# Attention over image and text tokens with a top-2 expert feed-forward

A Trainium2 kernel in raw Bass, and a series of changes to it. Each change is traced through the code, then its result is given.

A host-side planner builds one list, `ORDER`, and every engine walks it, taking the stages that belong to it: layer norms, bf16-split queries and keys, scores, exponentials, values, projection and routing. Expert weights are cut into 24 chunks, three per expert: the sync engine loads a chunk into `wts`, the scalar engine forms the high part (`whi`, counted by `s_whi`) and Pool subtracts it to form the low part (`low_part`, counted by `s_wlo`). After `ORDER`, 42 slot tiles of 128 token rows run with experts chosen at run time: Pool gathers rows into the two halves of `mx_in`, the tensor engine runs `slot_T`, `up`, `hidden_T` and `down`, and Pool adds the results into `out`. All ordering between engines is by explicit semaphores, and PSUM is shared through three ring banks, `psS` and `psO`.

## The inputs

The reference program's inputs, by name, type and shape:

~~~text
x: float32 [4, 3, 96, 96]
txt: float32 [4, 512, 192]
L0_tok_W: float32 [192, 768]
L0_tok_b: float32 [192]
L0_tok_class_token: float32 [1, 192]
L0_tok_pos_embedding: float32 [37, 192]
L0_attn_w_qkv: float32 [192, 576]
L0_attn_b_qkv: float32 [576]
L0_attn_w_out: float32 [192, 192]
L0_attn_b_out: float32 [192]
L0_attn_w_mem: float32 [192, 192]
L0_attn_b_mem: float32 [192]
L0_attn_memory: float32 [1, 64, 192]
L0_ffn_router_w: float32 [8, 192]
L0_ffn_w1: float32 [8, 192, 768]
L0_ffn_w2: float32 [8, 768, 192]
~~~

## The kernel

This version passes the check below. Parts that the changes do not touch are left out, as marked.

~~~python
from contextlib import ExitStack
import concourse.bass as bass
from concourse import mybir
from concourse.alu_op_type import AluOpType as ALU
F32 = mybir.dt.float32
BF16 = mybir.dt.bfloat16
U32 = mybir.dt.uint32
I32 = mybir.dt.int32
F32R = mybir.dt.float32r
ACT = mybir.ActivationFunctionType
AX = mybir.AxisListType.X
P = 128
B = 4
D = 192
DL = D - P
H, HD = 12, 16
NPATCH = 36
NIMG = NPATCH + 1
NTXT = 512
T = NIMG + NTXT
TT = 5
NT = B * TT
PD = 768
PC = PD // P
MEM = 64
GH = 4
G = H // GH
KQ = 6 * HD
KM = KQ + 4
KEYS = 5 * P
SIDE = 64
MROW = 32
QC = 183
NC = T // QC
VW = 32
NE, DFF, TOPK = 8, 768, 2
FC = DFF // P
SLOT_TILES = (B * T * TOPK + NE * (P - 1)) // P
EXP_TILES = (B * T + P - 1) // P
EPS = 1e-5
NROWS = B * T + P
HOTS = 10
STEP = 1.5 * P * 2.0 ** 23
SW = 1152
Q_PARTS, K_PARTS = (0, 0, 0, 1, 1, 2), (0, 1, 2, 0, 1, 0)
QKC = 2 * D // P
CHUNKS_OF = ((0, 2), (2, 3))
R = 3
PB = 4
C_ID, C_TRI, C_ONE = 0, P, 2 * P
C_PREF = 3 * P
C_TAU = C_PREF + NE
C_K = C_TAU + SLOT_TILES
C_VALID = C_K + EXP_TILES
C_SEL = C_VALID + NT
C_ROW = C_SEL + NIMG
C_EMPTY = C_ROW + 2 * NT
C_COL = C_EMPTY + 1
C_N = C_COL + P
def rows_of(t):
    return P if t < TT - 1 else NIMG
WEIGHTS = ("w1a", "w1b", "w2")
CHUNKS = [(e, w) for e in range(NE) for w in WEIGHTS]
A_HIGH, A_LOW, B_BOTH, W2 = 0, DFF, 2 * DFF, 3 * DFF
EW = W2 + FC * 2 * D
EARLY = 11
EARLY_DFF = 3 * 3
LEAD = 16
PHASE = 0.42
WORK = {"xT": 0.3, "qk": 1.3, "v": 0.7, "split": 0.75, "stack": 0.5, "max": 0.8, "norm": 0.8, "attT": 0.3, "proj": 1.4,
        "rstd": 2.0, "ln2": 0.3, "ln2T": 0.3, "router": 0.4, "whi": 2.0, "wload": 0.5}
LAG = 0.21
MODE = 0.11
SPAN = {"img": 2.3, "xT": 0.25, "qk": 1.46, "v": 0.74, "maxT": 0.46, "norm": 0.34, "attT": 0.25, "proj": 0.70, "ln2T": 0.25,
        "router": 0.34, "score": 0.325}
PULL = 0.1
AHEAD = 24.0
def span(s):
    if s[0] == "stack":
        return (0.40, 0.22)[s[2]]
    if s[0] == "max":
        return ((0.22 if s[3] < GH else 0.24) if s[2] < TT - 1 else (0.33 if s[3] < 2 else 0.30))
    if s[0] == "value":
        return 0.34 * (2 if s[1] % TT == TT - 1 else 1)
    return SPAN.get(s[0])
def needs(s):
    kind, i = s[0], s[1]
    batch = G * NC * TT
    if kind == "ln1":
# ... lines 90 to 103 left out
        return [("swapped", i)] + ([("score", (i - 1) * batch - 1)] if i >= 2 else [])
    if kind == "first":
        return [("moments", NT - 1)]
    if kind == "max":
        return [("loaded", i)]
    if kind == "negmax":
        return [("max", i, TT - 1, 2)] + ([("maxT", i - 2)] if i >= 2 else [])
    if kind == "maxT":
        return [("negmax", i)]
    if kind == "score":
        return (([("exp", i - 2)] if i >= 2 else []) + ([("value", i - PB)] if i >= PB else []) +
                ([("offset", i // (NC * TT))] if i % (NC * TT) == 0 else []))
    if kind == "value":
        return [("exp", i)] + ([("keep", i // TT - 1)] if i % TT == 0 and i else [])
    if kind == "keep":
        b = i // (G * NC)
        return [("value", i * TT + TT - 1)] + ([("att", (b - 1) * TT - 1)] if b >= 2 else [])
    if kind == "norm":
        return [("keep", (i // TT + 1) * G * NC - 1)] + ([("turned", i - 2)] if i >= 2 and s[2] else [])
    if kind == "wload":
        return [("value", (B - 1) * batch - 1), ("load", B - 1, G - 1)] + ([("att", (B - 1) * TT - 1)] if i >= EARLY_DFF else [])
    if kind == "whi":
        return [("landed", i)]
    before = {"attT": "att", "proj": "attT", "ln2": "rstd", "ln2T": "ln2", "router": "ln2T"}
    if kind == "rstd":
        return [("proj", i * TT + TT - 1)]
    if kind == "ln2":
        return [("rstd", i // TT)]
    return [(before[kind], i)] if kind in before else []
class Clocks:
    def __init__(self):
        self.now = dict.fromkeys(("PE", "DVE", "ACT", "POOL", "SP"), 0.0)
        self.free, self.jobs, self.columns = [0.0] * R, 0, False
        self.at = {("refined", 0): 0.0}
    def on(self, engine, cost, ready=0.0):
        self.now[engine] = max(self.now[engine], ready) + cost
        return self.now[engine]
    def ready(self, s):
        when = 0.0
        for k in needs(s):
            if k not in self.at:
                return None
            if not (s[0] == "score" and k[0] == "value"):
                when = max(when, self.at[k])
        return when
    def idle(self, s):
        when, i = self.ready(s), s[1]
        if when is None:
            return None
        if span(s) is None:
            engine = "POOL" if s[0] == "split" and i >= TT else {"keep": "ACT", "whi": "ACT", "swap": "SP", "load": "SP", "wload": "SP"}.get(s[0], "DVE")
            return max(0.0, when - max(self.now[engine], self.now["PE"]))
        if s[0] not in ("score", "value"):
            when = max(when, self.free[self.jobs % R])
        return max(0.0, when - self.now["PE"]) + (MODE if (s[0] == "value") != self.columns else 0.0)
    def issue(self, s):
        kind, i, at, on = s[0], s[1], self.at, self.on
        when, end, done = self.ready(s), None, None
        if span(s) is not None:
            ring = kind not in ("score", "value")
            if ring:
                slot = self.jobs % R
                self.jobs += 1
                when = max(when, self.free[slot])
            end = on("PE", span(s) + (MODE if (kind == "value") != self.columns else 0.0), when) + LAG
            self.columns = kind == "value"
            at[s] = end
        if kind == "img":
            done = on("DVE", 0.4, end)
        elif kind == "moments":
            at[s] = on("DVE", 0.55)
        elif kind == "first":
            a = on("ACT", 3.2, on("DVE", 0.25))
            at[("refined", 1)] = on("DVE", 0.9, a)
        elif kind in ("ln1", "ln2"):
            at[s] = on("DVE", 0.4, when) + 0.05
            if kind == "ln2":
                on("SP", 1.4, at[s])
        elif kind in ("xT", "attT", "ln2T"):
            at[("turned", i)] = end
            done = on("ACT", 0.45, end)
            at[s] = done + 0.1
        elif kind in ("qk", "v"):
            done = at[s] = on("ACT", 0.49 if kind == "qk" else 0.38, end)
        elif kind == "split":
            at[s] = (on("DVE", 0.95, when) if i < TT else on("POOL", 1.8, when)) + 0.08
        elif kind == "stack":
            at[("turned", i, s[2])] = end
            done = at[s] = on("ACT", (0.82, 0.5)[s[2]], max(end, when))
        elif kind == "swap":
            at[s] = on("SP", 0.4, when)
            at[("swapped", i)] = at[s] + 5.0
        elif kind == "load":
            at[s] = on("SP", 5.5, when)
            at[("loaded", i * G + s[2])] = at[s] + 2.3
        elif kind == "max":
            done = on("DVE", 0.61 if s[2] < TT - 1 or s[3] < 2 else 0.4, end) + 0.05
        elif kind == "negmax":
            at[s] = on("DVE", 0.66, when) + 0.08
        elif kind == "maxT":
            done = on("ACT", 1.25, end)
            at[("offset", i)] = on("SP", 2.5, done + 0.1) + 2.1
        elif kind == "score":
            at[("exp", i)] = on("ACT", 0.73, max(end, at.get(("value", i - PB), 0.0))) + 0.08
        elif kind == "keep":
            at[s] = on("ACT", 0.47, when) + 0.08
        elif kind == "norm":
            done = on("DVE", 0.6, end)
            if s[2]:
                at[("att", i)] = on("DVE", 0.38) + 0.05
        elif kind == "proj":
            done = on("DVE", 0.36, end) + 0.05
            at[s] = on("DVE", 0.65)
        elif kind == "rstd":
            at[s] = on("DVE", 0.9, on("ACT", 3.2, on("DVE", 0.25)))
        elif kind == "router":
            done = on("DVE", 0.2, end)
        elif kind == "whi":
            on("ACT", (0.81, 1.62, 1.15)[i % 3], when)
        elif kind == "wload":
            at[("landed", i)] = on("SP", 0.5, when) + 5.0
        if done is not None and span(s) is not None and kind not in ("score", "value"):
            self.free[slot] = done
        at.setdefault(s, when)
def plan():
    front = lambda b: [("ln1", b * TT), ("ln1", b * TT + 1), ("xT", b * TT)] + [s for t in range(TT + 1) for s in (
        ([("ln1", b * TT + t + 2)] if t + 2 < TT else []) +
        ([("xT", b * TT + t + 1)] if t + 1 < TT else []) +
        ([("qk", b * TT + t), ("v", b * TT + t)] + [("split", b * TT + t, x) for x in range(2)] if t < TT else []) +
        ([("stack", b * TT + t - 1, x) for x in range(2)] if 1 <= t else []))] + [("swap", b)]
    maxima = lambda g: [("max", g, t, j) for t in range(TT) for j in range(GH + 1 if t < TT - 1 else 3)] + [("negmax", g)]
    merge = lambda b: [s for t in range(TT + 2) for s in (
        ([("norm", b * TT + t, l) for l in range(2)] if t < TT else []) +
        ([("attT", b * TT + t - 1)] if 1 <= t <= TT else []) +
        ([("proj", b * TT + t - 2)] if 2 <= t else []))]
    gate = lambda b: [("rstd", b)] + [s for t in range(TT + 2) for s in (
        ([("ln2", b * TT + t)] if t < TT else []) +
        ([("ln2T", b * TT + t - 1)] if 1 <= t <= TT else []) +
        ([("router", b * TT + t - 2)] if 2 <= t else []))]
    units, NG = TT * NC, B * G
    scores, values, images, maxes, rest, loads, weights = streams = [[] for _ in range(7)]
    def spread(stream, stages, start, end):
        cost = [WORK.get(s[0], 0.1) for s in stages]
        done = 0.0
        for s, c in zip(stages, cost):
            stream.append((start + (end - start) * (done + c / 2) / sum(cost), s))
            done += c
    for n in range(NG * units):
        k = n % TT
        scores.append((n - 1.0, ("score", n)))
        values.append((n - k + (2.0 if k < 2 else 5.0), ("value", n)))
        if k == TT - 1:
            values.append((n + 1.0, ("keep", n // TT)))
    spread(rest, front(0), -40.0, -20.0)
    loads += [(-20.0 + j, ("load", 0, j)) for j in range(G)]
    spread(images, [s for b in range(1, B) for s in [("img", b)] + [("moments", b * TT + t) for t in range(TT)]] +
           [("first", 1)], -20.0, -12.0)
    spread(maxes, maxima(0) + [("maxT", 0)], -12.0, -1.0)
    for g in range(1, NG):
        spread(maxes, maxima(g), units * (g - 2 + PHASE), units * (g - 1 + PHASE))
        maxes.append((units * (g - 1 + PHASE) + 1.5, ("maxT", g)))
    maxes.sort(key=lambda z: z[0])
    for b in range(B):
        at = b * G * units
        if b + 1 < B:
            spread(rest, front(b + 1), at, at + units * (1 + PHASE) - LEAD)
            loads += [(at + units * (1 + PHASE) - LEAD + 3.0 * j, ("load", b + 1, j)) for j in range(G)]
        if b > 0:
            spread(rest, merge(b - 1) + gate(b - 1), at + (units * (1 + PHASE) - LEAD if b + 1 < B else 0), at + G * units)
    early = [("wload", k) for k in range(EARLY_DFF)] + [("whi", k) for k in range(EARLY_DFF)]
    spread(weights, early, (NG - G) * units + 1, (NG - 1) * units)
    spread(weights, [("wload", k) for k in range(EARLY_DFF, EARLY)] + [("whi", k) for k in range(EARLY_DFF, EARLY)],
           (NG - 1) * units, NG * units - 4)
    order, clocks, head = [], Clocks(), [0] * len(streams)
    while any(h < len(x) for h, x in zip(head, streams)):
        first = [(x[h][0], n, x[h][1]) for n, (h, x) in enumerate(zip(head, streams)) if h < len(x)]
        due = min(x for x, _, _ in first)
        choice = [(clocks.idle(s) + PULL * (x - due), x, n, s) for x, n, s in first
                  if x <= due + AHEAD and clocks.idle(s) is not None]
        _, _, n, s = min(choice)
        clocks.issue(s)
        order.append(s)
        head[n] += 1
    order += merge(B - 1) + gate(B - 1) + [("gates",)] + [("wload", k) for k in range(EARLY, len(CHUNKS))]
    order += [("whi", k) for k in range(EARLY, len(CHUNKS))]
    return order
ORDER = plan()
JOBS = {"img": "D", "mem": "AA", "memT": "AA", "xT": "A", "qk": "A", "v": "A", "stack": "A", "max": "D",
        "maxT": "A", "norm": "D", "attT": "A", "proj": "D", "ln2T": "A", "router": "D", "rank": "DD"}
def ring_plan():
    place, drains, count = {}, [], {"A": 0, "D": 0}
    for s in [("mem",), ("img", 0), ("memT",)] + ORDER + [("rank",)]:
        for part, who in enumerate(JOBS.get(s[0], "")):
            count[who] += 1
            place[s + (part,)] = len(drains)
            drains.append((who, count[who]))
    return place, drains
PLACE, DRAINS = ring_plan()
def build(nc, a, out):
    ctx = ExitStack()
    sb = lambda name, shape, dt=F32: ctx.enter_context(nc.sbuf_tensor(name, shape, dt))
    sem = lambda name: ctx.enter_context(nc.semaphore(name))
    with ctx:
        cst = sb("cst", [P, C_N])
        ident, tri, ones = cst[:, C_ID:C_ID + P], cst[:, C_TRI:C_TRI + P], cst[:, C_ONE:C_ONE + P]
        identb = sb("identb", [P, P], BF16)
        top = lambda name, shape, dt=F32: nc.sbuf_tensor(name, shape, dt, side="right")
# ... lines 311 to 337 left out
        with ExitStack() as first:
            fsb = lambda name, shape: first.enter_context(nc.sbuf_tensor(name, shape, F32))
# ... lines 340 to 381 left out
        with ExitStack() as attention:
            asb = lambda name, shape, dt=F32: attention.enter_context(nc.sbuf_tensor(name, shape, dt))
# ... lines 384 to 390 left out
                    qkp = asb("qk_parts", [P, 2, 3, 2 * D], BF16)
                    rest = asb("rest", [P, 2 * D])
                    partsT = asb("partsT", [P, QKC, 3, KEYS], BF16)
                    oT = [asb("oT0", [P, G, 2, T])]
            mx = asb("mx", [P, 2, TT, GH])
            mt = asb("mt", [P, 2, TT, GH, 2])
            mp = asb("mp", [P, 2, TT, GH, 4], BF16)
            mrow = asb("mrow", [MROW + 8, T], BF16)
            pr = asb("pr", [P, PB, 2, 2 * QC])
            oT.append(asb("oT1", [P, G, 2, T]))
            rec = asb("rec", [P, 2, G, GH])
            prod = asb("prod", [P, 2, G, GH, HD])
            att = asb("att", [P, 2, D])
        wts = sb("wts", [P, NE, EW], F32R)
        psS = ctx.enter_context(nc.psum_tensor("psS", [P, 2, 2, 512], F32))
        psO = ctx.enter_context(nc.psum_tensor("psO", [P, 512], F32))
        rings = ctx.enter_context(nc.psum_tensor("rings", [P, R, 512], F32))
        ring = [rings[:, i, :] for i in range(R)]
        swap = nc.dram_tensor("parts_transposed", (B, 2 * D, 3, KEYS), BF16, kind="Internal").ap()
        xrow = nc.dram_tensor("normalised", (NROWS, 2 * P), F32, kind="Internal").ap()
        ld_cst, ld_img, ld_first, ld_txt, ld_qkv, ld_mem, ld_out = (sem(n) for n in (
            "ld_cst", "ld_img", "ld_first_txt", "ld_txt", "ld_qkv", "ld_mem", "ld_out"))
        ld_w = [sem(f"ld_weights_up{e}") for e in range(NE)]
        ld_w2 = [sem(f"ld_weights_down{e}") for e in range(NE)]
        s_whi, s_wlo = sem("s_weights_high"), sem("s_weights_low")
        s_hst, s_xst = sem("s_residual_stored"), sem("s_normalised_stored")
        s_ring = sem("s_ring")
        s_dr = {"A": sem("s_drain_act"), "D": sem("s_drain_dve")}
        s_chain = sem("s_chain")
        s_achain = sem("s_achain")
        s_const = sem("s_const")
        s_var, s_r0 = sem("s_var"), sem("s_r0")
        s_xn = sem("s_xn")
        s_split, s_split_pool = sem("s_split"), sem("s_split_pool")
        s_pchain = sem("s_pchain")
        s_memsplit = sem("s_memsplit")
        s_koff, s_koffst = sem("s_koff"), sem("s_koff_placed")
        s_swap = sem("s_swap_stored")
        s_load = [sem(f"s_stacked_group{j}") for j in range(G)]
        s_neg = sem("s_neg")
        s_mrow = sem("s_mrow")
        s_moff = sem("s_moff")
        s_score, s_exp, s_value, s_keep = sem("s_score"), sem("s_exp"), sem("s_value"), sem("s_keep")
        s_att = sem("s_att")
        s_ln2 = sem("s_ln2")
        s_shift, s_p = sem("s_shift"), sem("s_p")
# ... lines 437 to 441 left out
        s_xh = sem("s_slot_xT_high")
        s_x = [sem("s_slot_x_even"), sem("s_slot_x_odd")]
        s_mx, s_mxT = sem("s_slot_xT_ps"), sem("s_slot_xT")
        s_h, s_g, s_hTp = sem("s_hidden"), sem("s_gelu"), sem("s_hiddenT_ps")
        s_hThi, s_hT = sem("s_hiddenT_high"), sem("s_hiddenT")
        s_y, s_ysum, s_ysb = sem("s_y"), sem("s_y_sum"), sem("s_y_sbuf")
        s_acc = sem("s_accumulated")
        W = DFF // 2
        N_CONST = 14
        def bank(key):
            return ring[PLACE[key] % R]
        def job_free(eng, key):
            k = PLACE[key] - R
            if k >= 0:
                who, n = DRAINS[k]
                eng.wait_ge(s_dr[who], n)
        def job_done(eng, key):
            eng.wait_ge(s_ring, PLACE[key] + 1)
        def drained(eng, key):
            who, n = DRAINS[PLACE[key]]
            eng.wait_ge(s_dr[who], n)
        def expert_part(k):
            e, w = CHUNKS[k]
            blocks = wts[:, e, W2:EW].rearrange("p (x l d) -> p x l d", l=2, d=D)
            return {"w1a": (wts[:, e, A_HIGH:A_HIGH + DFF], wts[:, e, A_LOW:A_LOW + DFF]),
                    "w1b": (wts[0:DL, e, B_BOTH:W2], wts[DL:P, e, B_BOTH:W2]),
                    "w2": (blocks[:, :, 0, :], blocks[:, :, 1, :])}[w]
        def split_done(eng, i, step):
            eng.wait_ge(*((s_split, 2 * i + step + 1) if i < TT else (s_split_pool, 2 * (i - TT) + step + 1)))
        block = ctx.enter_context(nc.Block())
        @block.sync
        def _(sp):
            sp.dma_start(cst[:], a["cst"]).then_inc(ld_cst, 16)
            def load(dst, src, done):
                sp.dma_start(dst[0][:], a[src][0:P, :]).then_inc(done, 16)
                sp.dma_start(dst[1][:], a[src][P:P + dst[1].shape[0], :]).then_inc(done, 16)
            def load_text(b, done):
                sp.dma_start(h_all[:, b * TT:b * TT + TT - 1, :],
                             a["txt"][b].rearrange("(t p) d -> p t d", p=P)).then_inc(done, 16)
# ... lines 481 to 496 left out
            for s in ORDER:
# ... lines 498 to 528 left out
                    sp.dma_start(xrow[r:r + n, D:2 * P], xn[0:n, i, P:D]).then_inc(s_xst, 16)
                elif s[0] == "wload":
                    k = s[1]
                    e, w = CHUNKS[k]
                    if k == 0:
                        sp.wait_ge(s_value, (B - 1) * G * NC * TT)
                        split_done(sp, NT - 1, 1)
                        sp.wait_ge(s_swap, 16 * B)
                    elif k == EARLY_DFF:
                        sp.wait_ge(s_att, (B - 1) * TT)
                    elif k == EARLY:
                        sp.wait_ge(s_value, B * G * NC * TT)
                    elif k == 3 * (NE - 2) + 2:
                        job_done(sp, ("attT", NT - 1, 0))
                    raw = expert_part(k)
                    if w == "w1b":
                        for dst in raw:
                            sp.dma_start(dst.bitcast(F32), a["w1"][P:D, e * DFF:(e + 1) * DFF]).then_inc(ld_w[e], 16)
                    elif w == "w1a":
                        sp.dma_start(raw[1].bitcast(F32), a["w1"][0:P, e * DFF:(e + 1) * DFF]).then_inc(ld_w[e], 16)
                    else:
                        sp.dma_start(raw[1].bitcast(F32), a["w2"][:, e * FC * D:(e + 1) * FC * D].rearrange(
                            "p (x d) -> p x d", d=D)).then_inc(ld_w2[e], 16)
        @block.gpsimd
        def _(pool):
            fills = [f for v in val for f in (
                (v[:], 0.0), (v[:, 0:TT - 1, :, HD:HD + 1], 1.0),
                (v[0:NIMG, TT - 1:TT, :, HD:HD + 1], 1.0), (v[MEM:P, TT:TT + 1, :, HD:HD + 1], 1.0))] + [
                     (xT[1][DL:DL + 1, :, :], 1.0), (qk[0:MEM, 0, 0:D], 0.0), (mv[:], 1.0), (mx[:], 0.0),
                     (mt[:], 0.0), (logit[:], 0.0)]
            for k, (dst, v) in enumerate(fills):
                pool.memset(dst, v).then_inc(s_const, 1)
                pool.wait_ge(s_const, k + 1)
            steps = [0]
            def link(ins):
                steps[0] += 1
                ins.then_inc(s_pchain, 1)
                pool.wait_ge(s_pchain, steps[0])
            def low_part(k):
                e, w = CHUNKS[k]
                high, low = expert_part(k)
                pool.wait_ge(s_whi, k + 1)
                if w == "w1b":
                    high = stage[DL:P, e % 2, 0:DFF]
                for x in range(3):
                    part = slice(x * DFF // 3, (x + 1) * DFF // 3) if w != "w2" else slice(x * FC // 3, (x + 1) * FC // 3)
                    at_part = (slice(None), part) if w != "w2" else (slice(None), part, slice(None))
                    ins = pool.tensor_tensor(low[at_part], low[at_part].bitcast(F32), high[at_part], ALU.subtract)
                ins.then_inc(s_wlo, 1)
                pool.wait_ge(s_wlo, k + 1)
            split_done(pool, TT - 1, 1)
            for s in ORDER:
                if s[0] == "split" and s[1] >= TT:
                    _, i, step = s
                    n = rows_of(i % TT)
                    high, middle, low = (qkp[0:n, i % 2, part, :] for part in range(3))
                    if step == 0:
                        drained(pool, ("qk", i, 0))
                        job_done(pool, ("stack", i - 2, 1, 0))
                        link(pool.tensor_copy(high, qk[0:n, i % 2, :]))
                        link(pool.tensor_tensor(rest[0:n, :], qk[0:n, i % 2, :], high, ALU.subtract))
                    else:
                        link(pool.tensor_copy(middle, rest[0:n, :]))
                        link(pool.tensor_tensor(low, rest[0:n, :], middle, ALU.subtract))
                    pool.sem_inc(s_split_pool, 1)
                elif s[0] == "whi":
                    low_part(s[1])
            def gather(i):
                pool.indirect_dma_start(
                    out=mx_in[:, i % 2, :], out_offset=None, in_=xrow,
                    in_offset=bass.IndirectOffsetOnAxis(ap=row[:, i:i + 1], axis=0)).then_inc(s_x[i % 2], 16)
            pool.wait_ge(s_xst, 16 * (2 * NT + 1))
            pool.wait_ge(s_route, 1)
            for i in range(2):
                gather(i)
            for i in range(2, 4):
                pool.wait_ge(s_mx, i - 1)
                gather(i)
            for i in range(SLOT_TILES):
                if i + 4 < SLOT_TILES:
                    pool.wait_ge(s_mx, i + 3)
                    gather(i + 4)
                pool.wait_ge(s_ysb, i + 1)
                if i == 0:
                    pool.wait_ge(s_hst, 16 * (NT + 1))
                else:
                    pool.wait_ge(s_acc, 16 * i)
                pool.indirect_dma_start(
                    out=out, out_offset=bass.IndirectOffsetOnAxis(ap=row[:, i:i + 1], axis=0),
                    in_=yb[:, i % 2, :], in_offset=None, compute_op=ALU.add).then_inc(s_acc, 16)
            pool.wait_ge(s_acc, 16 * SLOT_TILES)
        @block.scalar
        def _(act):
            def power(n0, n1, k):
                act.wait_ge(s_var, k)
                act.activation(lnv[:, n0:n1], ve[:, n0:n1], ACT.Ln).then_inc(s_achain, 1)
                act.wait_ge(s_achain, k)
                act.activation(r0[:, n0:n1], lnv[:, n0:n1], ACT.Exp, scale=-0.5).then_inc(s_r0, 1)
            def transposed(dst, key, buf, n):
                job_done(act, key)
                act.activation(dst[0][:, buf, 0:n], bank(key)[:, 0:n], ACT.Copy)
                act.activation(dst[1][0:DL, buf, 0:n], bank(key)[0:DL, P:P + n], ACT.Copy).then_inc(s_dr["A"], 1)
# ... lines 631 to 643 left out
            def transposed_parts(key, x, n, col):
                c0, c1 = CHUNKS_OF[x]
                job_done(act, key)
                src = bank(key)[:].bitcast(BF16)[:, 0:(c1 - c0) * 3 * P].rearrange("p (x t) -> p x t", t=P)
                dst = partsT[:, c0:c1].rearrange("p c s t -> p (c s) t")
                ins = act.activation(dst[:, :, col:col + n], src[:, :, 0:n], ACT.Copy)
                if n == NIMG:
                    ins = act.activation(dst[:, :, T:KEYS - MEM], src[:, :, 0:KEYS - MEM - T], ACT.Copy)
                ins.then_inc(s_dr["A"], 1)
# ... lines 653 to 655 left out
            for s in ORDER:
# ... lines 657 to 696 left out
                    act.wait_ge(s_score, n + 1)
                    if n >= PB:
                        act.wait_ge(s_value, n - PB + 1)
                    act.activation(pr[:, n % PB], psS[:, n % 2, :, 0:2 * QC], ACT.Exp, scale=HD ** -0.5).then_inc(s_exp, 1)
                elif kind == "keep":
                    c = s[1]
                    g, q = divmod(c, NC)
                    b = g // G
                    act.wait_ge(s_value, (c + 1) * TT)
                    if b >= 2:
                        act.wait_ge(s_att, (b - 1) * TT)
                    act.activation(oT[b % 2][:, g % G, :, q * QC:(q + 1) * QC],
                                   psO[:, 0:2 * QC].rearrange("p (l q) -> p l q", l=2), ACT.Copy).then_inc(s_keep, 1)
                elif kind == "gates":
                    act.wait_ge(s_shift, 2)
                    act.activation(w8b[:], w8[:], ACT.Exp).then_inc(s_p, 1)
                    act.activation(gw[:, 1, :], dd[:], ACT.Exp).then_inc(s_p, 1)
                elif kind == "whi":
                    k = s[1]
                    e, w = CHUNKS[k]
                    high, low = expert_part(k)
                    if w == "w1a":
                        act.wait_ge(ld_w[e], 16 * 3)
                    elif w == "w2":
                        act.wait_ge(ld_w2[e], 16)
                    if w == "w1b":
                        if e >= 2:
                            act.wait_ge(s_wlo, 3 * (e - 2) + 2)
                        act.activation(stage[DL:P, e % 2, 0:DFF], low.bitcast(F32), ACT.Copy)
                        act.activation(high, high.bitcast(F32), ACT.Copy).then_inc(s_whi, 1)
                    else:
                        act.activation(high, low.bitcast(F32), ACT.Copy).then_inc(s_whi, 1)
                elif kind == "rstd":
                    power(s[1] * TT, (s[1] + 1) * TT, s[1] + 3)
            def gelu(i, cur):
                act.wait_ge(s_h, i + 1)
                act.wait_ge(s_hTp, i - 1) if not isinstance(i, int) or i >= 2 else None
                act.activation(hg[:, cur, :].rearrange("p (a f) -> p a f", a=2), psS[:, cur, :, 0:W], ACT.Gelu_apprx_tanh).then_inc(s_g, 1)
            def high(i, cur):
                act.wait_ge(s_hTp, i + 1)
                act.wait_ge(s_y, i - 1) if not isinstance(i, int) or i >= 2 else None
                for half in range(2):
                    act.activation(hTh[:, cur, half * W:(half + 1) * W], ring[1 + half][:, 0:W], ACT.Copy).then_inc(s_hThi, 1)
            def result(i, cur):
                act.wait_ge(s_ysum, i + 1)
                act.wait_ge(s_acc, 16 * i - 16) if not isinstance(i, int) or i >= 2 else None
                act.activation(yb[:, cur, :], ysum[:, cur, :], ACT.Copy, scale=gate_of[:, bass.ds(i, 1)]).then_inc(s_ysb, 1)
            def item(i, cur):
                high(i, cur)
                if isinstance(i, int) and i == 1:
                    act.wait_ge(s_gates, 1)
                if not isinstance(i, int) or i >= 1:
                    result(i - 1, 1 - cur)
                if not isinstance(i, int) or i + 1 < SLOT_TILES:
                    gelu(i + 1, 1 - cur)
# ... lines 752 to 761 left out
        def _(pe):
            def group(dst, pairs, **kw):
                for n, (l, r) in enumerate(pairs):
                    ins = pe.matmul(dst, l, r, start=(n == 0), stop=(n == len(pairs) - 1), **kw)
                return ins
            def transpose2(dst, src, n):
                pe.transpose(dst[:, 0:n], src[:, 0:P], ident[0:n, 0:n])
                return pe.transpose(dst[0:DL, P:P + n], src[:, P:D], ident[0:n, 0:n])
            pe.wait_ge(ld_cst, 16)
            def image(b):
                key = ("img", b, 0)
                job_free(pe, key)
                group(bank(key)[0:NIMG, 0:D], [(cst[0:2, C_SEL:C_SEL + NIMG], clsb[:])] +
                      [(patchT[:, k, b, :], tokw[:, k, :]) for k in range(PC)]).then_inc(s_ring, 1)
# ... lines 776 to 783 left out
            def transpose_parts(key, x, buf, n):
                c0, c1 = CHUNKS_OF[x]
                job_free(pe, key)
                for c in range(c0, c1):
                    for part in range(3):
                        at_col = ((c - c0) * 3 + part) * P
                        ins = pe.transpose(bank(key)[:].bitcast(BF16)[:, at_col:at_col + n],
                                           qkp[0:n, buf, part, c * P:(c + 1) * P], identb[0:n, 0:n])
                ins.then_inc(s_ring, 1)
# ... lines 793 to 921 left out
                    for x in range(2):
                        ins = pe.matmul(psO[:, 0:SLOT_TILES], hot[:, q * HOTS + j, :], sel[:, q % 2, j, x, :],
                                        start=(q + j + x == 0), stop=(q == 2 * NT // HOTS - 1 and j == HOTS - 1 and x == 1))
                ins.then_inc(s_list, 1)
            for q in range(2 * NT // HOTS):
                pe.wait_ge(s_onehot, 2 * NT // HOTS + q + 1)
                for j in range(HOTS):
                    ins = pe.matmul(psO[:, SLOT_TILES:4 * SLOT_TILES], hot[:, q * HOTS + j, :],
                                    sel[:, q % 2, j].rearrange("p c t -> p (c t)"),
                                    start=(q + j == 0), stop=(q == 2 * NT // HOTS - 1 and j == HOTS - 1))
                ins.then_inc(s_list, 1)
            def load_expert(i):
                return pe.value_load(tex[0:1, bass.ds(i, 1)], min_val=0, max_val=NE - 1)
            def slot_T(i, cur, pair, down_next=False):
                pe.wait_ge(s_mxT, 1) if isinstance(i, int) and i == 1 else None
                pe.wait_ge(s_x[cur], 16 * (pair + 1))
                pe.transpose(ring[0][:, 0:P], mx_in[:, cur, 0:P], ident)
                if down_next:
                    pe.wait_ge(s_hT, 2 * i - 3)
                pe.transpose(ring[0][:, P:2 * P], mx_in[:, cur, P:2 * P], ident).then_inc(s_mx, 1)
            def up(i, cur, e):
                pe.wait_ge(s_mxT, i + 1)
                part = lambda off: wts[:, bass.ds(e, 1), off:off + W].rearrange("p o n -> p (o n)")
                for half in range(2):
                    a_high, a_low, b_both = (part(x + half * W) for x in (A_HIGH, A_LOW, B_BOTH))
                    ins = group(psS[:, cur, half, 0:W],
                                [(xh[:, cur, 0:P], a_high), (xl[:, cur, 0:P], a_high), (xh[:, cur, 0:P], a_low),
                                 (xh[:, cur, P:2 * P], b_both), (xl[:, cur, P:2 * P], b_both)])
                ins.then_inc(s_h, 1)
            def hidden_T(i, cur):
                pe.wait_ge(s_g, i + 1)
                for c in range(FC):
                    ins = pe.transpose(ring[1 + c // 3][:, (c % 3) * P:(c % 3 + 1) * P], hg[:, cur, c * P:(c + 1) * P], ident)
                ins.then_inc(s_hTp, 1)
            def down(i, cur, e):
                for c in range(FC):
                    if c == FC // 2:
                        pe.wait_ge(s_hT, 2 * i + 2)
                    rows_c, w0 = slice(c * P, (c + 1) * P), W2 + c * 2 * D
                    wide = (psO[:, 0:2 * D], hTh[:, cur, rows_c], wts[:, bass.ds(e, 1), w0:w0 + 2 * D].rearrange("p o n -> p (o n)"))
                    narrow = (psO[:, 0:D], hTl[:, cur, rows_c], wts[:, bass.ds(e, 1), w0:w0 + D].rearrange("p o n -> p (o n)"))
                    for x in ((wide, narrow) if c == 0 else (narrow, wide)):
                        ins = pe.matmul(*x, start=(c == 0 and x is wide), stop=(c == FC - 1 and x is wide))
                ins.then_inc(s_y, 1)
            pe.wait_ge(s_route, 1)
            pe.wait_ge(s_wlo, len(CHUNKS))
            for c in range(2):
                drained(pe, ("rank", c))
            slot_T(0, 0, 0)
            up(0, 0, load_expert(0))
            slot_T(1, 1, 0)
            hidden_T(0, 0)
            up(1, 1, load_expert(1))
            pe.wait_ge(s_gates, 1)
            with pe.Fori(0, SLOT_TILES // 2 - 1) as pair:
                for u in range(2):
                    i = 2 * pair + u
                    e, e2 = load_expert(i), load_expert(i + 2)
                    slot_T(i + 2, u, pair + 1, True)
                    down(i, u, e)
                    hidden_T(i + 1, 1 - u)
                    up(i + 2, u, e2)
            for i in range(SLOT_TILES - 2, SLOT_TILES):
                e = load_expert(i)
                pe.wait_ge(s_hT, 2 * i + 1)
                down(i, i % 2, e)
                if i == SLOT_TILES - 2:
                    hidden_T(i + 1, 1)
        @block.vector
        def _(dve):
            steps = [0]
            def link(ins):
                steps[0] += 1
                ins.then_inc(s_chain, 1)
                dve.wait_ge(s_chain, steps[0])
            def refine(n0, n1, k):
                v, r, t = ve[:, n0:n1], r0[:, n0:n1], rn[:, n0:n1]
                dve.wait_ge(s_r0, k)
                link(dve.tensor_tensor(t, r, r, ALU.mult))
                link(dve.tensor_tensor(t, t, v, ALU.mult))
                link(dve.tensor_scalar(t, t, -0.5, 1.5, ALU.mult, ALU.add))
                link(dve.tensor_tensor(rstd[:, n0:n1], t, r, ALU.mult))
            def normalise(i):
                n = rows_of(i % TT)
                return dve.tensor_scalar(xn[0:n, i, :], h_all[0:n, i, :], mv[0:n, i, 0:1], rstd[0:n, i:i + 1],
                                         ALU.subtract, ALU.mult)
            def moments(i):
                n = rows_of(i % TT)
                link(dve.bn_stats(stats[0:n, i, :], h_all[0:n, i, :]))
                dve.bn_aggr(mv[0:n, i, :], stats[0:n, i, :]).then_inc(s_chain, 1)
                steps[0] += 1
            def split(step, n, buf):
                high, middle, low = (qkp[0:n, buf, part, :] for part in range(3))
                if step == 0:
                    link(dve.tensor_copy(high, qk[0:n, buf, :]))
                    return dve.tensor_tensor(rest[0:n, :], qk[0:n, buf, :], high, ALU.subtract)
                link(dve.tensor_copy(middle, rest[0:n, :]))
                return dve.tensor_tensor(low, rest[0:n, :], middle, ALU.subtract)
# ... lines 1020 to 1022 left out
            def image(b):
                job_done(dve, ("img", b, 0))
                dve.tensor_tensor(h_all[0:NIMG, b * TT + TT - 1, :], bank(("img", b, 0))[0:NIMG, 0:D], pos[:],
                                  ALU.add).then_inc(s_dr["D"], 1)
                drained(dve, ("img", b, 0))
            def variances(n0, n1):
                dve.wait_ge(s_chain, steps[0])
                dve.tensor_scalar(ve[:, n0:n1], mv[:, n0:n1, 1], EPS, None, ALU.add).then_inc(s_var, 1)
# ... lines 1031 to 1043 left out
            for s in ORDER:
                kind = s[0]
                if kind in ("gates", "wload", "whi", "swap", "load"):
                    continue
                i = s[1]
# ... lines 1049 to 1219 left out
            def slot_T(i, cur):
                dve.wait_ge(s_mx, i + 1)
                dve.wait_ge(s_h, i - 1) if not isinstance(i, int) or i >= 2 else None
                dve.tensor_copy(xh[:, cur, :], ring[0][:, 0:2 * P]).then_inc(s_xh, 1)
                dve.wait_ge(s_xh, i + 1)
                dve.tensor_tensor(xl[:, cur, :], ring[0][:, 0:2 * P], xh[:, cur, :], ALU.subtract).then_inc(s_mxT, 1)
            def low(i, cur):
                for half in range(2):
                    cols = slice(half * W, (half + 1) * W)
                    dve.wait_ge(s_hThi, 2 * i + 1 + half)
                    dve.tensor_tensor(hTl[:, cur, cols], ring[1 + half][:, 0:W], hTh[:, cur, cols],
                                      ALU.subtract).then_inc(s_hT, 1)
            def total(i, cur):
                dve.wait_ge(s_y, i + 1)
                dve.wait_ge(s_ysb, i - 1) if not isinstance(i, int) or i >= 2 else None
                dve.tensor_copy(ysum[:, cur, :], psO[:, D:2 * D]).then_inc(s_half, 1)
                dve.wait_ge(s_half, i + 1)
                dve.tensor_tensor(ysum[:, cur, :], psO[:, 0:D], ysum[:, cur, :], ALU.add).then_inc(s_ysum, 1)
# ... lines 1238 to 1252 left out
def kernel(x, txt, L0_tok_W, L0_tok_b, L0_tok_class_token, L0_tok_pos_embedding, L0_attn_w_qkv, L0_attn_b_qkv,
# ... lines 1254 to 1289 left out
    arrays = {
# ... lines 1291 to 1302 left out
        "w1": f(L0_ffn_w1).transpose(1, 0, 2).reshape(D, NE * DFF),
        "w2": f(L0_ffn_w2).reshape(NE, FC, P, D).transpose(2, 0, 1, 3).reshape(P, NE * FC * D),
    }
    nc = bacc.Bacc("TRN2", target_bir_lowering=False, num_devices=1)
    ins, aps = {}, {}
    for name, v in arrays.items():
        v = np.ascontiguousarray(v)
        ins["in_" + name] = v
        aps[name] = nc.dram_tensor("in_" + name, v.shape, mybir.dt.from_np(v.dtype), kind="ExternalInput").ap()
    out = nc.dram_tensor("out", (NROWS, D), F32, kind="ExternalOutput").ap()
# ... lines 1313 to 1316 left out
~~~

## The check

Each version is built for the chip and then run in the instruction-level simulator with its race detector on. The run must end, and the outputs must be finite and agree with the reference within bounds. A version can fail by a data race (a PSUM bank conflict among them), a semaphore race, a deadlock, NaN or inf, wrong values, a read of memory that it has not written, or a refusal by the build. The simulator fills memory that was never written with NaN and refuses most reads of bytes that still belong to an earlier tile.

## Change 1, to the kernel above

~~~diff
--- before.py
+++ after.py
@@ -941,6 +941,7 @@
                 pe.transpose(ring[0][:, P:2 * P], mx_in[:, cur, P:2 * P], ident).then_inc(s_mx, 1)
             def up(i, cur, e):
                 pe.wait_ge(s_mxT, i + 1)
+                pe.wait_ge(s_wlo, 3 * e + 3)
                 part = lambda off: wts[:, bass.ds(e, 1), off:off + W].rearrange("p o n -> p (o n)")
                 for half in range(2):
                     a_high, a_low, b_both = (part(x + half * W) for x in (A_HIGH, A_LOW, B_BOTH))
@@ -964,7 +965,6 @@
                         ins = pe.matmul(*x, start=(c == 0 and x is wide), stop=(c == FC - 1 and x is wide))
                 ins.then_inc(s_y, 1)
             pe.wait_ge(s_route, 1)
-            pe.wait_ge(s_wlo, len(CHUNKS))
             for c in range(2):
                 drained(pe, ("rank", c))
             slot_T(0, 0, 0)
~~~

The tensor engine's single wait for all of `s_wlo` before the slot tiles is replaced by a wait inside `up` for `3 * e + 3`, where `e` is the expert loaded at run time. Two things are to be checked: whether `s_wlo` at `3 * e + 3` covers every part of `wts` that `up` and `down` read for that expert, and whether `s_wlo` rises in the order of `CHUNKS`.

`CHUNKS` lists `w1a`, `w1b`, `w2` for each expert, so expert `e` owns chunks `3 * e` to `3 * e + 2`. `low_part(k)` starts with `pool.wait_ge(s_whi, k + 1)`, so its increment stands for the high and the low part of chunk k. A count of `3 * e + 3` therefore covers `A_HIGH`, `A_LOW` and `B_BOTH`, which `up` reads, and the `W2` columns, which `down` reads. Slots 0 and 1 have their `up` ahead of the `Fori`; each trip issues `up(i + 2, u, e2)`, reaching slot 41 of 42. Every `down` thus follows its own slot's `up` on one engine, where the Trainium skill's TensorE page keeps matmuls in program order.

The `weights` stream is taken from its head, `whi` 0 to 10, and 11 to 23 are appended. Each `low_part(k)` adds one and waits for `k + 1`, so `s_wlo` climbs in `CHUNKS` order to 24. `load_expert` is bounded by `NE - 1`, so the waits lie between 3 and 24. Pool issues `gather(0)` only after `low_part(23)`, and nothing in `low_part` waits for `up`.

Verdict: it passes the check.

Result: the version passed the check.

## Change 2, on top of change 1

~~~diff
--- before.py
+++ after.py
@@ -64,6 +64,7 @@
 A_HIGH, A_LOW, B_BOTH, W2 = 0, DFF, 2 * DFF, 3 * DFF
 EW = W2 + FC * 2 * D
 EARLY = 11
+BEFORE = 15
 EARLY_DFF = 3 * 3
 LEAD = 16
 PHASE = 0.42
@@ -123,7 +124,7 @@
     if kind == "wload":
         return [("value", (B - 1) * batch - 1), ("load", B - 1, G - 1)] + ([("att", (B - 1) * TT - 1)] if i >= EARLY_DFF else [])
     if kind == "whi":
-        return [("landed", i)]
+        return [("landed", i // 3)]
     before = {"attT": "att", "proj": "attT", "ln2": "rstd", "ln2T": "ln2", "router": "ln2T"}
     if kind == "rstd":
         return [("proj", i * TT + TT - 1)]
@@ -221,7 +222,7 @@
         elif kind == "whi":
             on("ACT", (0.81, 1.62, 1.15)[i % 3], when)
         elif kind == "wload":
-            at[("landed", i)] = on("SP", 0.5, when) + 5.0
+            at[("landed", i // 3)] = on("SP", 0.5, when) + 5.0
         if done is not None and span(s) is not None and kind not in ("score", "value"):
             self.free[slot] = done
         at.setdefault(s, when)
@@ -272,7 +273,7 @@
             spread(rest, merge(b - 1) + gate(b - 1), at + (units * (1 + PHASE) - LEAD if b + 1 < B else 0), at + G * units)
     early = [("wload", k) for k in range(EARLY_DFF)] + [("whi", k) for k in range(EARLY_DFF)]
     spread(weights, early, (NG - G) * units + 1, (NG - 1) * units)
-    spread(weights, [("wload", k) for k in range(EARLY_DFF, EARLY)] + [("whi", k) for k in range(EARLY_DFF, EARLY)],
+    spread(weights, [("wload", k) for k in range(EARLY_DFF, EARLY + 1)] + [("whi", k) for k in range(EARLY_DFF, EARLY)],
            (NG - 1) * units, NG * units - 4)
     order, clocks, head = [], Clocks(), [0] * len(streams)
     while any(h < len(x) for h, x in zip(head, streams)):
@@ -284,7 +285,7 @@
         clocks.issue(s)
         order.append(s)
         head[n] += 1
-    order += merge(B - 1) + gate(B - 1) + [("gates",)] + [("wload", k) for k in range(EARLY, len(CHUNKS))]
+    order += merge(B - 1) + gate(B - 1) + [("gates",)] + [("wload", k) for k in range(EARLY + 1, len(CHUNKS))]
     order += [("whi", k) for k in range(EARLY, len(CHUNKS))]
     return order
 ORDER = plan()
@@ -410,8 +411,7 @@
         xrow = nc.dram_tensor("normalised", (NROWS, 2 * P), F32, kind="Internal").ap()
         ld_cst, ld_img, ld_first, ld_txt, ld_qkv, ld_mem, ld_out = (sem(n) for n in (
             "ld_cst", "ld_img", "ld_first_txt", "ld_txt", "ld_qkv", "ld_mem", "ld_out"))
-        ld_w = [sem(f"ld_weights_up{e}") for e in range(NE)]
-        ld_w2 = [sem(f"ld_weights_down{e}") for e in range(NE)]
+        ld_w = [sem(f"ld_weights{e}") for e in range(NE)]
         s_whi, s_wlo = sem("s_weights_high"), sem("s_weights_low")
         s_hst, s_xst = sem("s_residual_stored"), sem("s_normalised_stored")
         s_ring = sem("s_ring")
@@ -548,7 +548,7 @@
                         sp.dma_start(raw[1].bitcast(F32), a["w1"][0:P, e * DFF:(e + 1) * DFF]).then_inc(ld_w[e], 16)
                     else:
                         sp.dma_start(raw[1].bitcast(F32), a["w2"][:, e * FC * D:(e + 1) * FC * D].rearrange(
-                            "p (x d) -> p x d", d=D)).then_inc(ld_w2[e], 16)
+                            "p (x d) -> p x d", d=D)).then_inc(ld_w[e], 16)
         @block.gpsimd
         def _(pool):
             fills = [f for v in val for f in (
@@ -592,7 +592,9 @@
                         link(pool.tensor_tensor(low, rest[0:n, :], middle, ALU.subtract))
                     pool.sem_inc(s_split_pool, 1)
                 elif s[0] == "whi":
-                    low_part(s[1])
+                    k = s[1]
+                    if k < BEFORE:
+                        low_part(k)
             def gather(i):
                 pool.indirect_dma_start(
                     out=mx_in[:, i % 2, :], out_offset=None, in_=xrow,
@@ -601,10 +603,13 @@
             pool.wait_ge(s_route, 1)
             for i in range(2):
                 gather(i)
-            for i in range(2, 4):
-                pool.wait_ge(s_mx, i - 1)
-                gather(i)
+            for k in range(BEFORE, len(CHUNKS)):
+                low_part(k)
             for i in range(SLOT_TILES):
+                if i == 0:
+                    for x in (2, 3):
+                        pool.wait_ge(s_mx, x - 1)
+                        gather(x)
                 if i + 4 < SLOT_TILES:
                     pool.wait_ge(s_mx, i + 3)
                     gather(i + 4)
@@ -716,9 +721,7 @@
                     e, w = CHUNKS[k]
                     high, low = expert_part(k)
                     if w == "w1a":
-                        act.wait_ge(ld_w[e], 16 * 3)
-                    elif w == "w2":
-                        act.wait_ge(ld_w2[e], 16)
+                        act.wait_ge(ld_w[e], 16 * 4)
                     if w == "w1b":
                         if e >= 2:
                             act.wait_ge(s_wlo, 3 * (e - 2) + 2)
~~~

All loads of an expert now share `ld_w[e]`, the load of chunk `EARLY` moves into the planned stream, and Pool runs `low_part` from `BEFORE` on after two gathers. Two things are to be checked: whether the sync engine's `s_value` wait at `EARLY` can be met while `whi` waits for `ld_w[e]`, and whether the scalar engine's `s_wlo` waits can be met with `low_part` behind `s_route`.

Chunk 9 is `(3, "w1a")`, and its `whi` now waits for `ld_w[3]` at 64. Chunks 9 and 10 bring one and two DMAs, 48 in all; the last 16 come from chunk 11, the `w2` load. That chunk is `EARLY`, so the sync engine first executes `sp.wait_ge(s_value, B * G * NC * TT)`, a wait for all 180 value steps.

`plan` deals the five stages between 165 and 176, `whi` 9 at 170, while the last score has key 178. `needs` ties `wload` to value 134, so the planner takes chunk 11 as landed 5.0 after issue. The scalar engine, a strict FIFO, stops at `whi` 9 with 48 of 64. The exponentials behind it never run, the value steps that need them never count, `s_value` stays below 180, and chunk 11 is never loaded. The circle is closed.

`low_part` from 15 on, with the scalar engine's wait for 17 at chunk 22, stands behind `s_route`, after this point. There too, `low_part(15)` follows `gather(1)` without a wait for its completion.

Verdict: it deadlocks.

Result: the version deadlocked.

~~~text
DeadlockException: Deadlock detected!
simulate(): machine quiescent with 57 timeline(s) still parked — deadlock:
  core 0 I-2165: parked on SemWait { wait: SyncWait { sync_type: semaphore, id: 110, ant_name: Some("ld_weights3"), wait_mode: sem_ge_imm, wait_value: Some(64), wait_reg: None }, receive_overhead_ns: 8 }
  core 0 I-2167: parked on DeviceAcquire { device: Engine { engine: Activation, component: WAIT_STAGE }, role: OTHER, parts: DeviceParts { mask: 65535, mode: 0 } }
  core 0 I-2168: parked on DeviceAcquire { device: Engine { engine: Activation, component: WAIT_STAGE }, role: OTHER, parts: DeviceParts { mask: 65535, mode: 0 } }
  core 0 I-2170: parked on DeviceAcquire { device: Engine { engine: Activation, component: WAIT_STAGE }, role: OTHER, parts: DeviceParts { mask: 65535, mode: 0 } }
[cut]
~~~

## Change 3, on top of change 1

~~~diff
--- before.py
+++ after.py
@@ -64,6 +64,7 @@
 A_HIGH, A_LOW, B_BOTH, W2 = 0, DFF, 2 * DFF, 3 * DFF
 EW = W2 + FC * 2 * D
 EARLY = 11
+BEFORE = 15
 EARLY_DFF = 3 * 3
 LEAD = 16
 PHASE = 0.42
@@ -548,7 +549,7 @@
                         sp.dma_start(raw[1].bitcast(F32), a["w1"][0:P, e * DFF:(e + 1) * DFF]).then_inc(ld_w[e], 16)
                     else:
                         sp.dma_start(raw[1].bitcast(F32), a["w2"][:, e * FC * D:(e + 1) * FC * D].rearrange(
-                            "p (x d) -> p x d", d=D)).then_inc(ld_w2[e], 16)
+                            "p (x d) -> p x d", d=D)).then_inc(ld_w[e], 16)
         @block.gpsimd
         def _(pool):
             fills = [f for v in val for f in (
@@ -592,7 +593,9 @@
                         link(pool.tensor_tensor(low, rest[0:n, :], middle, ALU.subtract))
                     pool.sem_inc(s_split_pool, 1)
                 elif s[0] == "whi":
-                    low_part(s[1])
+                    k = s[1]
+                    if k < BEFORE:
+                        low_part(k)
             def gather(i):
                 pool.indirect_dma_start(
                     out=mx_in[:, i % 2, :], out_offset=None, in_=xrow,
@@ -601,10 +604,15 @@
             pool.wait_ge(s_route, 1)
             for i in range(2):
                 gather(i)
-            for i in range(2, 4):
-                pool.wait_ge(s_mx, i - 1)
-                gather(i)
+            for i in range(2):
+                pool.wait_ge(s_x[i], 16)
+            for k in range(BEFORE, len(CHUNKS)):
+                low_part(k)
             for i in range(SLOT_TILES):
+                if i == 0:
+                    for x in (2, 3):
+                        pool.wait_ge(s_mx, x - 1)
+                        gather(x)
                 if i + 4 < SLOT_TILES:
                     pool.wait_ge(s_mx, i + 3)
                     gather(i + 4)
~~~

The `w2` load now increments `ld_w[e]`, and Pool runs `low_part` for chunks from `BEFORE` on after its first two gathers have landed. Two things are to be checked: whether the deferred `low_part` calls can run without a circular wait through `s_route` and `s_wlo`, and whether `ld_w[e]` and `ld_w2[e]` reach the counts for which `whi` waits, with the loaded bytes in place.

Pool forms chunks 0 to 14 during `ORDER`, so `s_wlo` is 15 ahead of `s_route`. Among the `whi` stages only chunk 22 asks for more, `3 * (7 - 2) + 2 = 17`, and its `whi` is appended after `("gates",)`. The scalar engine's slot work behind it waits for `s_h`, which `up` raises after `pe.wait_ge(s_route, 1)`. This place closes no circle, and the weights are needed much earlier.

For expert 0 the sync engine issues one DMA for `w1a`, two for `w1b` and now one for `w2`, all with `then_inc(ld_w[e], 16)`: 64 in total. No line holds chunk 2 back until `whi` 0 has passed. That stage executes `act.wait_ge(ld_w[e], 16 * 3)`, and 48 can be made up by increments that include those of `w2`. The Trainium skill's DMA page says that DMA completion is not FIFO per issuing engine and that a shared semaphore can be filled by a later DMA. The scalar engine may then copy `A_LOW` before `w1a` has landed.

A second fault follows: the `w2` branch still waits for `ld_w2[e]` at 16, while its load now counts on `ld_w[e]`. That is `whi` 2, behind `whi` 0.

Verdict: it fails with a semaphore race.

Result: the version failed with a semaphore race.

~~~text
SemaphoreRace: Activation (I-2054) waits for semaphore $107 ld_weights_up0 >= 48, which can be met by SP (I-346) (incremented it to 16), SP (I-347) (incremented it to 32), SP (I-348) (incremented it to 48) and also by SP (I-347) (incremented it to 32), SP (I-348) (incremented it to 48), SP (I-349) (incremented it to 64): on hardware the wait may pass after either.
~~~

## Change 4, on top of change 1

~~~diff
--- before.py
+++ after.py
@@ -64,6 +64,7 @@
 A_HIGH, A_LOW, B_BOTH, W2 = 0, DFF, 2 * DFF, 3 * DFF
 EW = W2 + FC * 2 * D
 EARLY = 11
+BEFORE = 15
 EARLY_DFF = 3 * 3
 LEAD = 16
 PHASE = 0.42
@@ -592,7 +593,9 @@
                         link(pool.tensor_tensor(low, rest[0:n, :], middle, ALU.subtract))
                     pool.sem_inc(s_split_pool, 1)
                 elif s[0] == "whi":
-                    low_part(s[1])
+                    k = s[1]
+                    if k < BEFORE:
+                        low_part(k)
             def gather(i):
                 pool.indirect_dma_start(
                     out=mx_in[:, i % 2, :], out_offset=None, in_=xrow,
@@ -601,10 +604,15 @@
             pool.wait_ge(s_route, 1)
             for i in range(2):
                 gather(i)
-            for i in range(2, 4):
-                pool.wait_ge(s_mx, i - 1)
-                gather(i)
+            for i in range(2):
+                pool.wait_ge(s_x[i], 16)
+            for k in range(BEFORE, len(CHUNKS)):
+                low_part(k)
             for i in range(SLOT_TILES):
+                if i == 0:
+                    for x in (2, 3):
+                        pool.wait_ge(s_mx, x - 1)
+                        gather(x)
                 if i + 4 < SLOT_TILES:
                     pool.wait_ge(s_mx, i + 3)
                     gather(i + 4)
~~~

Pool now runs `low_part` for chunks from `BEFORE` on after `s_route` and the landing of the first two gathers, and issues gathers 2 and 3 after that. Two things are to be checked: whether `s_route` can be reached while the scalar engine's `w1b` branch waits for `s_wlo`, and whether the first `slot_T` and `up` calls can proceed without gathers 2 and 3.

Pool forms chunks 0 to 14 during `ORDER`, so `s_wlo` is 15 at `pool.wait_ge(s_route, 1)`. The `w1b` branch asks for 14 at expert 6 and 17 at expert 7, chunk 22. That `whi` is appended after `("gates",)`, so both `s_p` exponentials precede it. The vector engine, which drains `"rank": "DD"`, skips `whi` by `continue`. Behind chunk 22 the scalar engine has chunk 23 and slot functions fed by `s_h`, which `up` raises after the tensor engine's own `s_route` wait. Routing proceeds with the scalar engine parked; then `low_part(15)` and `low_part(16)` supply 17, and the count runs to 24.

`slot_T(0, 0, 0)` and `slot_T(1, 1, 0)` need 16 on `s_x[0]` and `s_x[1]`, which gathers 0 and 1 give. Pool waits for both, so these gathers are complete before the Q7 cores start `low_part(15)`. `up(0, ...)` needs `s_mxT` at 1 and `s_wlo` at 24 or less, neither from gathers 2 and 3. Those wait for `s_mx` at 1 and 2, so each half of `mx_in` has been read before it is refilled.

Verdict: it passes the check.

Result: the version passed the check.
